# A change to a kernel

A Trainium2 kernel in raw Bass. Each change is traced through the code before it is run; then its result is given, and at the end why.

## The inputs

The reference program's inputs, by name, type and shape:

~~~text
x: float32 [12500, 96]
src: int32 [200000]
dst: int32 [200000]
edge_attr_96: float32 [200000, 96]
L0_gnn_Wq: float32 [96, 96]
L0_gnn_bq: float32 [96]
L0_gnn_Wk: float32 [96, 96]
L0_gnn_bk: float32 [96]
L0_gnn_We: float32 [96, 96]
L0_gnn_be: float32 [96]
L0_gnn_Wv: float32 [96, 96]
L0_gnn_bv: float32 [96]
L1_gnn_Wl: float32 [96, 96]
L1_gnn_bl: float32 [96]
L1_gnn_Wr: float32 [96, 96]
L1_gnn_gamma: float32 [96]
L1_gnn_beta: float32 [96]
~~~

## The kernel

This version passes the check below. Parts that the changes do not touch are left out, as marked.

~~~python
from contextlib import ExitStack
import concourse.bass as bass
from concourse import mybir
F32 = mybir.dt.float32
BF16 = mybir.dt.bfloat16
I32 = mybir.dt.int32
I16 = mybir.dt.int16
ALU = mybir.AluOpType
ACT = mybir.ActivationFunctionType
AX_X = mybir.AxisListType.X
P = 128
HEADS = 8
PARTS = 3
WIN = P // PARTS
ROWS_W = WIN * PARTS
TILES = 4
ROWS = P * TILES
RING = 4
EPS = 1e-5
Z_EPS = 1e-6
CLIP = 5.0
ROUND = 1.5 * 2.0 ** 23
def graph_attention_then_sage_kernel(nc, x, src, dst, edge_attr_t, Wq, bq, Wk, bk, We, be, Wv, bv,
                                     Wl, bl, Wr, gamma, beta, out):
    N, D = x.shape
    E = src.shape[0]
    DH = D // HEADS
    KV = 2 * D
    KVQ = 3 * D
    MSG = D + HEADS
    NB = -(-(-(-E // ROWS)) // RING) * RING
    RINGS = NB // RING
    G = -(-N // ROWS)
    NT = G * TILES
    NPAD = G * ROWS
    FULL = N // P
    REST = N - FULL * P
    USED = -(-N // P)
    LASTB = NB - RING
    STRIDE = (RINGS - 2) // (G - 1)
    BPG = STRIDE * RING
    LATE = RING - 1
    QCH = NB // 4
    WHOLE = E // ROWS
    assert G % 2 == 1 and NB % 4 == 0 and QCH <= P and WHOLE > 3 * QCH and N + WIN <= NPAD and N < 2 ** 15
    assert RINGS - 2 == STRIDE * (G - 1)
    def start_of(b):
        return min(b * ROWS, E - ROWS) if isinstance(b, int) else b * ROWS
    def only_repeats(b):
        return isinstance(b, int) and repeated_partitions(b) == P
    def gathers(k, w, j):
        return w * sum(not only_repeats(b) for b in range(k, NB, RING)) + (j + 1)
    def repeated_partitions(b):
        return min(max(b * ROWS - (E - ROWS), 0), ROWS) // TILES
    kv_tab = nc.dram_tensor("kv_tab", [NPAD, KV], F32, kind="Internal").ap()
    q_tab = nc.dram_tensor("q_tab", [NPAD * PARTS, D], BF16, kind="Internal").ap()
    rel_tab = nc.dram_tensor("rel_tab", [NB, ROWS], I16, kind="Internal").ap()
    h1_tab = nc.dram_tensor("h1_tab", [NPAD, D], F32, kind="Internal").ap()
    def node_rows(table, g):
        return table[bass.ds(g * ROWS, ROWS), :].rearrange("(t p) f -> p t f", p=P)
    def edges(vec, b):
        return vec[bass.ds(start_of(b), ROWS)]
    with ExitStack() as ctx:
        def sb(name, shape, dt=F32):
            return ctx.enter_context(nc.sbuf_tensor(name, shape, dt))
        def sem(name):
            return ctx.enter_context(nc.semaphore(name))
        x_sb = sb("x_sb", [P, NT, D])
# ... lines 69 to 91 left out
        def setup_only(columns):
            taken[0] += columns
            return h_flat[:, taken[0] - columns:taken[0]]
# ... lines 95 to 136 left out
        psum = ctx.enter_context(nc.psum_tensor("psum", [P, 8, 512], F32))
# ... lines 138 to 143 left out
        s_x = sem("s_x")
# ... lines 145 to 166 left out
        s_sum_step = sem("s_sum_step")
# ... lines 168 to 237 left out
        CONSTS = 13
        PADDED, IOTAS, IDENTITY, ONE, ONE_ROWS, CLEARED = 1, 4, 6, 9, 13, 14
        X_FIRST, X_LOADS = 3, 4
        def passes(eng):
            eng.wait_ge(s_base, 1)
            return eng.value_load(passes_i[0:1, 0:1], min_val=1, max_val=N // WIN + 1)
        def base_of(eng, b, w):
            first = eng.value_load(base_i[0:1, bass.ds(b, 1)], min_val=0, max_val=N - 1)
            node = first + w * WIN
            return (node + (node > N) * (N - node)).with_bounds(min_val=0, max_val=N)
        def orderly(eng):
            eng.wait_ge(s_base, 1)
            return eng.value_load(orderly_i[0:1, 0:1], min_val=0, max_val=1)
        def edge_steps(eng, w, step, in_order=None, midway=(), behind=()):
            def one(b, k, j):
                step(b, k, w * NB + b, w * RINGS + j,
                     isinstance(b, int) and b == 0, isinstance(b, int) and b == NB - 1, j)
            def rings(g, i0, i1):
                with eng.Fori(i0, i1) as i:
                    j = i + (g * STRIDE + 1)
                    for k in range(RING):
                        one(j * RING + k, k, j)
            def between(stages, g):
                due = [(late, fn) for late, fn in stages if not (isinstance(g, int) and g < late)]
                if due:
                    with eng.If(in_order == 1):
                        for late, fn in due:
                            fn(g - late)
            def group_rings(g):
                if any(not (isinstance(g, int) and g < late) for late, fn in midway):
                    rings(g, 0, STRIDE // 2)
                    between(midway, g)
                    rings(g, STRIDE // 2, STRIDE)
                else:
                    rings(g, 0, STRIDE)
                between(behind, g)
# ... lines 274 to 304 left out
        def added(g, turns):
            return turns * NB + 2 if turns is not None else g * BPG + (BPG + LATE + 2)
        def node_stages(eng, *stages):
            depth = max(behind for behind, fn in stages)
            start = max(2, depth + depth % 2)
            rounds = (G - start) // 2
            def apart(s):
                for behind, fn in stages:
                    if 0 <= s - behind < G:
                        fn(s - behind, (s - behind) % 2, (s - behind) // 2)
            for s in range(start):
                apart(s)
            with eng.Fori(0, rounds) as r:
                for s in (start, start + 1):
                    for behind, fn in stages:
                        fn(r * 2 + (s - behind), (s - behind) % 2, r + (s - behind) // 2)
            for s in range(start + 2 * rounds, G + depth):
                apart(s)
        def stores(k):
            return 16 * ((G + 1 - k) // 2 + 1)
        def used_rows(g, t):
            return min(max(N - g * ROWS - t * P, 0), P)
        def is_last(g):
            return isinstance(g, int) and g == G - 1
        def group(g):
            return bass.ds(g * TILES, TILES)
        block = ctx.enter_context(nc.Block())
        @block.sync
        def _(sp):
# ... lines 334 to 365 left out
            def store_tables(g, k, j):
                sp.wait_ge(s_kvq_out, g + 3)
                sp.dma_start(node_rows(kv_tab, g), kvq_out[:, k, :, 0:KV]).then_inc(s_kvst[k], 16)
                sp.wait_ge(s_qlow, g + 3)
                sp.dma_start(q_tab[bass.ds(g * ROWS * PARTS, ROWS * PARTS), :]
                             .rearrange("(t p s) f -> p t (s f)", p=P, s=PARTS),
                             q_out[:, k, :, :, :].rearrange("p t s f -> p t (s f)")).then_inc(s_qst[k], 16)
            node_stages(sp, (0, store_tables))
            with sp.Fori(0, passes(sp)) as w:
                def load(b, k, n, turn, first, last, j):
# ... lines 376 to 393 left out
                def load1(b, k, n, turn, first, last, j):
                    if only_repeats(b):
                        return
                    sp.wait_ge(s_agg1, n + 1)
                    sp.dma_start(idx[:, k, :], edges(src, b).rearrange("(p t) -> p t", t=TILES)).then_inc(s_idx1[k], 16)
                def load_own(g):
                    sp.wait_ge(s_h1st, 16 * (G + 1))
                    sp.wait_ge(s_own_ps, g + 1)
                    sp.sem_inc(s_gate, 1)
                    sp.dma_start(normed[:, 0, :, :], node_rows(h1_tab, g)).then_inc(s_own_ld, 16)
                edge_steps(sp, w, load1, in_order, midway=[(0, load_own)])
            other_groups(sp, in_order, [(-1, load_own)])
            def store_out(g, k, j):
                sp.wait_ge(s_o, g + 1)
                if is_last(g):
                    for t in range(TILES):
                        rows = used_rows(g, t)
                        if rows:
                            at = g * ROWS + t * P
                            sp.dma_start(out[at:at + rows, :], h_sb[0:rows, g * TILES + t, :]).then_inc(s_out, 16)
                else:
                    sp.dma_start(node_rows(out, g), h_sb[:, group(g), :]).then_inc(s_out, 16)
            node_stages(sp, (0, store_out))
            sp.wait_ge(s_out, 16 * (G - 1 + USED - (G - 1) * TILES))
        @block.gpsimd
        def _(pool):
            def made(ins, count=[0]):
                ins.then_inc(s_pool, 1)
                count[0] += 1
                pool.wait_ge(s_pool, count[0])
# ... lines 424 to 438 left out
            def third_part(g, k, j):
                pool.wait_ge(s_qmid, g + 1)
                pool.sem_inc(s_gate, 1)
                pool.tensor_tensor(q_out[:, k, :, 2, :], q_rest[:, k, :, :], q_out[:, k, :, 1, :],
                                   ALU.subtract).then_inc(s_qlow, 1)
            node_stages(pool, (0, third_part))
            for k in range(2):
                pool.wait_ge(s_kvst[k], stores(k))
            with pool.Fori(0, passes(pool)) as w:
                def gather(b, k, n, turn, first, last, j):
                    if only_repeats(b):
                        return
                    pool.wait_ge(s_idx[k], gathers(k, w, j) * 16)
                    pool.sem_inc(s_gate, 1)
                    pool.wait_ge(s_msg, n + 1)
                    pool.sem_inc(s_gate, 1)
                    for t in range(TILES):
                        pool.indirect_dma_start(
                            out=kv_slot[k][:, t, :], out_offset=None, in_=kv_tab[:, :],
                            in_offset=bass.IndirectOffsetOnAxis(ap=idx[:, k, t:t + 1], axis=0)).then_inc(s_kv[k], 16)
                edge_steps(pool, w, gather)
            pool.wait_ge(s_acc0, 1)
            for k in range(RING):
                pool.memset(h1_slot[k][:, :, D:D + 1], 1.0).then_inc(s_ones_col, 1)
                pool.wait_ge(s_ones_col, k + 1)
            pool.wait_ge(s_h1st, 16 * (G + 1))
            with pool.Fori(0, passes(pool)) as w:
                def gather1(b, k, n, turn, first, last, j):
                    if only_repeats(b):
                        return
                    pool.wait_ge(s_idx1[k], gathers(k, w, j) * 16)
                    pool.sem_inc(s_gate, 1)
                    for t in range(TILES):
                        pool.indirect_dma_start(
                            out=h1_slot[k][:, t, 0:D], out_offset=None, in_=h1_tab[:, :],
                            in_offset=bass.IndirectOffsetOnAxis(ap=idx[:, k, t:t + 1], axis=0)).then_inc(s_h1g[k], 16)
                edge_steps(pool, w, gather1)
            pool.wait_ge(s_shift, 1)
            def shift(g, k, j):
                rows = h_sb[:, group(g), :]
                pool.wait_ge(s_scaled, g + 1)
                pool.sem_inc(s_gate, 1)
                pool.tensor_tensor(rows, rows, shift_b[:, :].unsqueeze(1).to_broadcast([P, TILES, D]),
                                   ALU.add).then_inc(s_shifted, 1)
            node_stages(pool, (0, shift))
        @block.tensor
        def _(pe):
            pe.wait_ge(s_pool, ONE_ROWS)
            pe.wait_ge(s_diag, 8)
            for c in range(4):
                part = slice(c * QCH, (c + 1) * QCH)
                pe.matmul(bank[2][0:1, part], ones[0:QCH, 0:1], diag_mn[0:QCH, part], start=True, stop=True)
                mm = pe.matmul(bank[3][0:1, part], ones[0:QCH, 0:1], diag_mx[0:QCH, part], start=True, stop=True)
            mm.then_inc(s_bc, 1)
            pe.wait_ge(s_rel_f, 4)
            for c in range(4):
                turned = rel_f[0:QCH, c, :].rearrange("q (p t) -> q t p", t=TILES)
                for t in range(TILES):
                    mm = pe.transpose(bank[4 + c][:, t * QCH:(t + 1) * QCH], turned[:, t, :], ident[0:QCH, 0:QCH])
            mm.then_inc(s_rel_t, 1)
            pe.wait_ge(s_const, 16 * CONSTS)
            pe.transpose(bank[0][0:D, 0:D], wl_in[:, :], ident[0:D, 0:D])
            pe.transpose(bank[0][0:D, P:P + D], wr_in[:, :], ident[0:D, 0:D]).then_inc(s_wt, 1)
            def turn_normed(g, k, j):
                pe.wait_ge(s_normed, g + 1)
                pe.wait_ge(s_kvq_out, g + 1)
                for t in range(TILES):
                    mm = pe.transpose(node_banks[k][0:D, t, KVQ:KVQ + P], normed[:, k, t, :], ident[:, :])
                mm.then_inc(s_ht_ps, 1)
            def project(k, tiles):
                for t in tiles:
                    mm = pe.matmul(node_banks[k][:, t, 0:KVQ], h_t[:, k, t * P:(t + 1) * P], wkvq[:, :],
                                   start=True, stop=True)
                return mm
            def project_most(g, k, j):
                pe.wait_ge(s_ht, g + 3)
                project(k, range(TILES - 1))
            def project_last(g, k, j):
                project(k, [TILES - 1]).then_inc(s_kvq, 1)
            pe.wait_ge(s_wt_sb, 1)
            pe.wait_ge(s_wq, 1)
            pe.wait_ge(s_base, 1)
            node_stages(pe, (1, project_most), (0, turn_normed), (1, project_last))
            pe.wait_ge(s_kvq_out, G + 2)
            turns, in_order = passes(pe), orderly(pe)
            def turn_sums(g):
                pe.wait_ge(s_mst, g + 1)
                pe.wait_ge(s_hout, g + 1)
                for t in range(TILES):
                    mm = pe.transpose(b_node[:, t * MSG:(t + 1) * MSG], acc_stage[0:MSG, t * P:(t + 1) * P],
                                      ident[0:MSG, 0:MSG])
                mm.then_inc(s_mt, 1)
            with pe.Fori(0, turns) as w:
                def aggregate(k, n):
                    pe.wait_ge(s_msg, n + 1 + RING)
                    pe.wait_ge(s_acc, n + 1)
                    for t in range(TILES):
                        mm = pe.matmul(b_agg[k % 2][0:MSG, 0:WIN], msg[:, k % 2, t, :], sel[:, k % 2, t, :],
                                       start=(t == 0), stop=(t == TILES - 1))
                    mm.then_inc(s_agg, 1)
                def step(b, k, n, turn, first, last, j):
                    edge = ea_t[:, k, :].rearrange("c (p t) -> c t p", t=TILES)
                    pe.wait_ge(s_ea[k], (turn + 1) * 16)
                    pe.wait_ge(s_kqe, n + 1)
                    for t in range(TILES):
                        mm = pe.matmul(b_e[k % 2][:, t * D:(t + 1) * D], edge[:, t, :], we[:, :],
                                       start=True, stop=True)
                    mm.then_inc(s_e, 1)
                    pe.wait_ge(s_qwin[k], (turn + 1) * 16)
                    pe.wait_ge(s_sel_t, n + 1)
                    pe.wait_ge(s_kq, n + RING - 1)
                    for t in range(TILES):
                        mm = pe.matmul(b_q[k % 2][:, t * D:(t + 1) * D], sel_t[:, k % 2, t, :], q_win[:, k, :],
                                       start=True, stop=True)
                    mm.then_inc(s_q, 1)
                    if not first:
                        aggregate((k - 1) % RING, n - 1)
                    if last:
                        aggregate(k, n)
                edge_steps(pe, w, step, in_order, midway=[(1, turn_sums)])
            other_groups(pe, in_order, [(0, turn_sums)])
            def own_product(g):
                pe.wait_ge(s_own_ld, g * 16 + 16)
                pe.wait_ge(s_own_t, g + 1)
                for t in range(TILES):
                    mm = pe.transpose(b_own_t[0:D, t * P:(t + 1) * P], normed[:, 0, t, :], ident[:, :])
                mm.then_inc(s_own_ps, 1)
                pe.wait_ge(s_own_t, g + 2)
                pe.wait_ge(s_hh, g + 1)
                for t in range(TILES):
                    mm = pe.matmul(b_own[:, t * D:(t + 1) * D], h_t[:, 0, t * P:(t + 1) * P], wr[:, :],
                                   start=True, stop=True)
                mm.then_inc(s_own_lin, 1)
            def neighbour_product(g):
                pe.wait_ge(s_fst, g + 1)
                pe.wait_ge(s_hh, g + 1)
                for t in range(TILES):
                    mm = pe.matmul(b_neigh[:, t * (D + 1):(t + 1) * (D + 1)], acc_stage[0:D + 1, t * P:(t + 1) * P], wl[:, :],
                                   start=True, stop=True)
                mm.then_inc(s_lin, 1)
                if not is_last(g):
                    with pe.If(g == 0):
                        pe.wait_ge(s_hh, 2)
                        pe.matmul(b_first[:, 0:TILES * D], ones[:, :], h_sb[:, group(0), :], start=True,
                                  stop=True).then_inc(s_first, 1)
            def sum_group(g):
                pe.wait_ge(s_hc, g + 1)
                pe.wait_ge(s_fsq, g + 1)
                if is_last(g):
                    for t in range(TILES):
                        rows = used_rows(g, t)
                        if rows:
                            at = slice(t * D, (t + 1) * D)
                            pe.matmul(b_sum[:, at], ones[0:rows, :], h_sb[0:rows, g * TILES + t, :],
                                      start=False, stop=True, skip_group_check=True)
                            mm = pe.matmul(b_sum_sq[:, at], ones[0:rows, :], node_squares[0:rows, t, :],
                                           start=False, stop=True, skip_group_check=True)
                else:
                    pe.matmul(b_sum[:, 0:TILES * D], ones[:, :], h_sb[:, group(g), :],
                              start=False, stop=False, skip_group_check=True)
                    mm = pe.matmul(b_sum_sq[:, 0:TILES * D], ones[:, :], node_squares, start=False, stop=False,
                                   skip_group_check=True)
                mm.then_inc(s_stat, 1)
            pe.wait_ge(s_ones_col, RING)
            pe.wait_ge(s_zero_ps, 1)
            with pe.Fori(0, turns) as w:
                def step1(b, k, n, turn, first, last, j):
                    if not only_repeats(b):
                        pe.wait_ge(s_h1g[k], gathers(k, w, j) * (16 * TILES))
                    pe.wait_ge(s_sel1, n + 3)
                    pe.wait_ge(s_acc1, n + 1)
                    for t in range(TILES):
                        mm = pe.matmul(b_agg[k % 2][0:D + 1, 0:WIN], h1_slot[k][:, t, :], sel[:, k % 2, t, :],
                                       start=(t == 0), stop=(t == TILES - 1))
                    mm.then_inc(s_agg1, 1)
                edge_steps(pe, w, step1, in_order, midway=[(0, own_product)], behind=[(0, neighbour_product), (1, sum_group)])
            other_groups(pe, in_order, [(-1, own_product), (0, neighbour_product), (1, sum_group)])
        @block.scalar
        def _(act):
            def deviation(k):
                return nc.scalar.activation(node_sq[:, k, :], node_sq[:, k, :], ACT.Sqrt, bias=eps[:, 0:1], scale=1.0 / D)
            act.wait_ge(s_const, 16 * CONSTS)
            nc.scalar.mul(wkvq[:, KV:KVQ], wkvq[:, KV:KVQ], float(DH) ** -0.5).then_inc(s_wq, 1)
            act.wait_ge(s_pool, ONE)
            def root(g, k, j):
                act.wait_ge(s_sqsum, g + 1)
                deviation(k).then_inc(s_std, 1)
            def rows_out(g, k, j):
                act.wait_ge(s_kvq, g + 3)
                act.wait_ge(s_kvst[k], (j + 1) * 16)
                act.wait_ge(s_qrest, g + 1)
                nc.scalar.copy(kvq_out[:, k, :, :], node_banks[k][:, :, 0:KVQ]).then_inc(s_kvq_out, 1)
            def square(g, k, j):
                act.wait_ge(s_cent, g + 1)
                nc.scalar.activation(squares[:, k, :, :], centred[:, k, :, :], ACT.Square).then_inc(s_sq, 1)
            def cut_off(g, k, j):
                act.wait_ge(s_ht_ps, g + 3)
                act.wait_ge(s_kvq, g + 1)
                nc.scalar.activation(h_t[0:D, k, :].rearrange("f (t p) -> f t p", p=P),
                                     node_banks[k][0:D, :, KVQ:KVQ + P], ACT.Relu).then_inc(s_ht, 1)
            def second_part(g, k, j):
                act.wait_ge(s_qrest, g + 3)
                nc.scalar.copy(q_out[:, k, :, 1, :], q_rest[:, k, :, :]).then_inc(s_qmid, 1)
            node_stages(act, (1, root), (3, rows_out), (0, square), (4, second_part), (1, cut_off))
            turns, in_order = passes(act), orderly(act)
            def stage_sums(g, turns=None):
                columns = acc[:, bass.ds(g * ROWS, ROWS)]
                act.wait_ge(s_acc, added(g, turns))
                act.wait_ge(s_mt, g + 1)
                act.sem_inc(s_gate, 1)
                nc.scalar.copy(acc_stage[0:MSG, :], columns).then_inc(s_mst, 1)
                act.wait_ge(s_mst, g + 1)
                act.sem_inc(s_gate, 1)
                nc.scalar.copy(columns, zero[0:MSG, :].to_broadcast([MSG, ROWS])).then_inc(s_clear, 1)
            def normalise(g):
                act.wait_ge(s_msq_step, g * 2 + 2)
                deviation(0).then_inc(s_mstd, 1)
                act.wait_ge(s_mrstd, g + 1)
                act.wait_ge(s_h1st, g * 16 + 16)
                for t in range(TILES):
                    made = nc.scalar.activation(normed[:, 0, t, :], centred[:, 0, t, :], ACT.Relu, scale=node_r[:, 0, t:t + 1])
                made.then_inc(s_h1, 1)
                act.wait_ge(s_h1, g + 2)
                nc.scalar.dma_start(node_rows(h1_tab, g), normed[:, 0, :, :]).then_inc(s_h1st, 16)
            with act.Fori(0, turns) as w:
                def step(b, k, n, turn, first, last, j):
                    act.wait_ge(s_clip, n + 1)
                    act.wait_ge(s_agg, n + 1)
                    nc.scalar.activation(msg[:, k % 2, :, D:MSG], score[:, :].rearrange("p (t h) -> p t h", h=HEADS),
                                         ACT.Exp).then_inc(s_exp, 1)
                edge_steps(act, w, step, in_order, midway=[(2, normalise)], behind=[(0, stage_sums)])
            other_groups(act, in_order, [(0, lambda g: stage_sums(g, turns)), (1, normalise)])
            def own_transposed(g):
                act.wait_ge(s_own_ps, g + 2)
                act.wait_ge(s_own_lin, g + 1)
                nc.scalar.copy(h_t[0:D, 0, :], b_own_t[0:D, :]).then_inc(s_own_t, 1)
            def stage_and_square(g, turns=None):
                act.wait_ge(s_acc1, added(g, turns))
                act.wait_ge(s_lin, g + 1)
                act.sem_inc(s_gate, 1)
                nc.scalar.copy(acc_stage[0:D + 1, :], acc[0:D + 1, bass.ds(g * ROWS, ROWS)]).then_inc(s_fst, 1)
                act.wait_ge(s_hc, g + 1)
                act.wait_ge(s_stat, g + 1)
                act.sem_inc(s_gate, 1)
                nc.scalar.activation(node_squares, h_sb[:, group(g), :], ACT.Square).then_inc(s_fsq, 1)
            with act.Fori(0, turns) as w:
                edge_steps(act, w, lambda b, k, n, turn, first, last, j: None, in_order,
                           midway=[(0, own_transposed)], behind=[(0, stage_and_square)])
            other_groups(act, in_order, [(-1, own_transposed), (0, lambda g: stage_and_square(g, turns))])
            act.wait_ge(s_var, 1)
            nc.scalar.activation(scale_b[:, :], scale_b[:, :], ACT.Sqrt, bias=eps[:, 0:1]).then_inc(s_bstd, 1)
        @block.vector
        def _(dve):
            def per_node(v):
                return v.unsqueeze(2).to_broadcast([P, TILES, D])
            def per_feature(v):
                return v.unsqueeze(1).to_broadcast([P, TILES, D])
            def counted(s_step, before):
                count = [0]
                def step(ins):
                    count[0] += 1
                    ins.then_inc(s_step, 1)
                    dve.wait_ge(s_step, before + count[0])
                return step
            def spread(rows, k, own_step, done):
                own_step(nc.vector.reduce_sum(node_sum[:, k, :], rows, AX_X))
                dve.sem_inc(s_gate, 1)
                nc.vector.scalar_tensor_tensor(out=centred[:, k, :, :], in0=per_node(node_sum[:, k, :]), scalar=-1.0 / D,
                                               in1=rows, op0=ALU.mult, op1=ALU.add).then_inc(done, 1)
            step = counted(s_win_step, 0)
            dve.wait_ge(s_dst_nat, 16 * (2 + NB - WHOLE))
            step(nc.vector.tensor_reduce(col_mn[0:QCH, :], dst_nat[0:QCH, :, :], AX_X, ALU.min))
            step(nc.vector.tensor_reduce(col_mx[0:QCH, :], dst_nat[0:QCH, :, :], AX_X, ALU.max))
            dve.wait_ge(s_pool, IDENTITY)
            for c in range(4):
                for diag, col in ((diag_mn, col_mn), (diag_mx, col_mx)):
                    nc.vector.tensor_scalar(diag[0:QCH, c * QCH:(c + 1) * QCH], ident[0:QCH, 0:QCH], col[0:QCH, c:c + 1],
                                            None, ALU.mult).then_inc(s_diag, 1)
            for c in range(4):
                nc.vector.tensor_scalar(rel_f[0:QCH, c, :], dst_nat[0:QCH, c, :], col_mn[0:QCH, c:c + 1],
                                        None, ALU.subtract).then_inc(s_rel_f, 1)
            dve.wait_ge(s_rel_f, 4)
            nc.vector.tensor_copy(rel_nat[0:QCH, :, :], rel_f[0:QCH, :, :]).then_inc(s_rel, 1)
            step(nc.vector.tensor_copy(iota_p, iota_pi))
            step(nc.vector.tensor_scalar(third, iota_p, (PARTS - 1) / 2.0, 1.0 / PARTS, ALU.subtract, ALU.mult))
            step(nc.vector.tensor_scalar(third, third, ROUND, None, ALU.add))
            step(nc.vector.tensor_scalar(row_node[:, :], third, ROUND, -float(WIN), ALU.subtract, ALU.add))
            nc.vector.tensor_copy(iota_w[:, :], iota_i[:, :])
            dve.wait_ge(s_bc, 1)
            step(nc.vector.tensor_copy(base_r, bank[2][0:1, 0:NB]))
            step(nc.vector.tensor_tensor(span_r, bank[3][0:1, 0:NB], base_r, ALU.subtract))
            step(nc.vector.tensor_reduce(span_m, span_r, AX_X, ALU.max))
            step(nc.vector.tensor_scalar(span_m, span_m, (WIN - 1) / 2.0, 1.0 / WIN, ALU.subtract, ALU.mult))
            step(nc.vector.tensor_scalar(span_m, span_m, ROUND, None, ALU.add))
            step(nc.vector.tensor_scalar(span_m, span_m, ROUND, 1.0, ALU.subtract, ALU.add))
            step(nc.vector.tensor_copy(passes_i[0:1, :], span_m))
            step(nc.vector.tensor_tensor(early[:, LATE:NB], due_i[:, 0:NB - LATE], base_r[:, LATE:NB], ALU.is_gt))
            step(nc.vector.tensor_reduce(early_m, early[:, LATE:NB], AX_X, ALU.max))
            step(nc.vector.tensor_tensor(early_m, early_m, span_m, ALU.add))
            nc.vector.tensor_scalar(orderly_i[0:1, :], early_m, 1.0, None, ALU.is_equal)
            dve.wait_ge(s_rel_t, 1)
            for c in range(4):
                step(nc.vector.tensor_scalar(dst_rel0[:, c * QCH:(c + 1) * QCH, :].rearrange("p q t -> p t q"),
                                             bank[4 + c][:, 0:TILES * QCH].rearrange("p (t q) -> p t q", t=TILES),
                                             float(WIN), None, ALU.add))
            for b in range(WHOLE, NB):
                rep = repeated_partitions(b)
                if rep:
                    step(nc.vector.memset(dst_rel0[0:rep, b, :], -1.0))
            step(nc.vector.tensor_copy(dst_rel[:, :, :], dst_rel0[:, :, :]))
            nc.vector.tensor_copy(base_i[0:1, :], base_r).then_inc(s_base, 1)
            dve.wait_ge(s_wt, 1)
            dve.wait_ge(s_pool, ONE_ROWS)
            nc.vector.tensor_copy(wl[0:D, 0:D], bank[0][0:D, 0:D])
            nc.vector.tensor_copy(wr[0:D, :], bank[0][0:D, P:P + D]).then_inc(s_wt_sb, 1)
            def sum_squares(g, k, j):
                dve.wait_ge(s_sq, g + 1)
                nc.vector.reduce_sum(node_sq[:, k, :], squares[:, k, :, :], AX_X).then_inc(s_sqsum, 1)
            def centre(g, k, j):
                if isinstance(g, int) and g == 0:
                    dve.wait_ge(s_x_first, 16)
                if isinstance(g, int) and g == X_FIRST:
                    dve.wait_ge(s_x, 16 * (X_LOADS + 1))
                spread(x_sb[:, group(g), :], k, counted(s_sum_step, g), s_cent)
            def scale(g, k, j):
                dve.wait_ge(s_std, g + 1)
                counted(s_rstd_step, g)(nc.vector.reciprocal(node_r[:, k, :], node_sq[:, k, :]))
                dve.wait_ge(s_ht_ps, g + 1)
                nc.vector.tensor_tensor(normed[:, k, :, :], centred[:, k, :, :], per_node(node_r[:, k, :]),
                                        ALU.mult).then_inc(s_normed, 1)
            def split_q(g, k, j):
                dve.wait_ge(s_kvq_out, g + 3)
                dve.wait_ge(s_qst[k], (j + 1) * 16)
                dve.sem_inc(s_gate, 1)
                nc.vector.tensor_copy(q_out[:, k, :, 0, :], kvq_out[:, k, :, KV:KVQ]).then_inc(s_qhigh, 1)
                dve.wait_ge(s_qhigh, g + 3)
                dve.wait_ge(s_qlow, g + 1)
                nc.vector.tensor_tensor(q_rest[:, k, :, :], kvq_out[:, k, :, KV:KVQ], q_out[:, k, :, 0, :],
                                        ALU.subtract).then_inc(s_qrest, 1)
            node_stages(dve, (1, sum_squares), (0, centre), (1, scale), (4, split_q))
            def move_windows(done, w, turned):
                nc.vector.tensor_scalar(dst_rel[:, :, :], dst_rel[:, :, :], float(WIN), None,
                                        ALU.subtract).then_inc(done, 1)
                if turned:
                    nc.vector.tensor_scalar(row_node[:, :], row_node[:, :], float(WIN), None, ALU.add).then_inc(done, 1)
                dve.wait_ge(done, (w + 1) * (2 if turned else 1))
            def select(b, k):
                return nc.vector.tensor_tensor(
                    sel[:, k % 2, :, :], iota_w[:, :].unsqueeze(1).to_broadcast([P, TILES, WIN]),
                    dst_rel[:, bass.ds(b, 1), :].rearrange("p a t -> p (a t)").unsqueeze(2).to_broadcast([P, TILES, WIN]),
                    ALU.is_equal)
            def add_sums(b, k, w, n, rows, s_from, credit, s_done):
                at = acc[0:rows, bass.ds(base_of(dve, b, w), WIN)]
                dve.wait_ge(s_from, n + 1 + credit)
                dve.wait_ge(s_done, n + 2)
                dve.sem_inc(s_gate, 1)
                nc.vector.tensor_tensor(at, at, b_agg[k % 2][0:rows, 0:WIN], ALU.add).then_inc(s_done, 1)
            dve.wait_ge(s_pool, CLEARED)
            turns, in_order = passes(dve), orderly(dve)
            def add_means(g):
                sums = b_node[:, 0:TILES * MSG].rearrange("p (t f) -> p t f", f=MSG)
                z = rz[:, 0, :].rearrange("p (t h) -> p t h", h=HEADS)
                heads = lambda v: v.rearrange("p t (h d) -> p t h d", h=HEADS)
                rows = x_sb[:, group(g), :]
                own_step = counted(s_z_step, g * 2)
                dve.wait_ge(s_mt, g + 2)
                own_step(nc.vector.tensor_scalar(z, sums[:, :, D:MSG], Z_EPS, None, ALU.add))
                own_step(nc.vector.reciprocal(z, z))
                nc.vector.tensor_tensor(heads(h_out[:, 0, :, :]), heads(sums[:, :, 0:D]),
                                        z.unsqueeze(3).to_broadcast([P, TILES, HEADS, DH]), ALU.mult).then_inc(s_hout, 1)
                dve.wait_ge(s_hout, g + 2)
                dve.sem_inc(s_gate, 1)
                nc.vector.tensor_tensor(rows, rows, h_out[:, 0, :, :], ALU.add).then_inc(s_res, 1)
            def centre1(g):
                rows = x_sb[:, group(g), :]
                dve.wait_ge(s_res, g + 1)
                dve.wait_ge(s_h1, g + 1)
                dve.sem_inc(s_gate, 1)
                spread(rows, 0, counted(s_msum_step, g), s_mcent)
                dve.wait_ge(s_mcent, g + 1)
                own_step = counted(s_msq_step, g * 2)
                own_step(nc.vector.tensor_tensor(node_squares, centred[:, 0, :, :], centred[:, 0, :, :], ALU.mult))
                nc.vector.reduce_sum(node_sq[:, 0, :], node_squares, AX_X).then_inc(s_msq_step, 1)
            def factors(g):
                dve.wait_ge(s_mstd, g + 1)
                nc.vector.reciprocal(node_r[:, 0, :], node_sq[:, 0, :]).then_inc(s_mrstd, 1)
            with dve.Fori(0, turns) as w:
                move_windows(s_pass, w, True)
                def select_t(b, k, n, turn):
                    dve.wait_ge(s_dstrow[k], (turn + 1) * 16)
                    dve.wait_ge(s_q, n + 1)
                    nc.vector.tensor_scalar(sel_t[:, k % 2, :, :], dst_row[:, k, :].rearrange("w (p t) -> w t p", t=TILES),
                                            row_node[0:ROWS_W, 0:1], None, ALU.is_equal).then_inc(s_sel_t, 1)
                def step(b, k, n, turn, first, last, j):
                    if first:
                        select_t(b, k, n, turn)
                    heads = lambda v: v.rearrange("p t (h d) -> p t h d", h=HEADS)
                    p3 = prod[:, :].rearrange("p (t f) -> p t f", f=D)
                    if not only_repeats(b):
                        dve.wait_ge(s_kv[k], gathers(k, w, j) * (16 * TILES))
                    dve.wait_ge(s_q, n + 3)
                    nc.vector.tensor_tensor(p3, kv_slot[k][:, :, 0:D], b_q[k % 2][:, 0:TILES * D]
                                            .rearrange("p (t f) -> p t f", f=D), ALU.mult).then_inc(s_kq, 1)
                    if not last:
                        select_t(b + 1, (k + 1) % RING, n + 1, turn + (k + 1) // RING)
                    dve.wait_ge(s_e, n + 3)
                    dve.wait_ge(s_kq, n + 1 + RING)
                    nc.vector.tensor_tensor(prod[:, :], prod[:, :], b_e[k % 2][:, 0:TILES * D], ALU.mult).then_inc(s_kqe, 1)
                    dve.wait_ge(s_agg, n + 1)
                    dve.sem_inc(s_gate, 1)
                    select(b, k)
                    dve.wait_ge(s_kqe, n + 3)
                    nc.vector.reduce_sum(score[:, :], prod[:, :].rearrange("p (g d) -> p g d", d=DH), AX_X).then_inc(s_dot, 1)
                    if not first:
                        add_sums(b - 1, (k - 1) % RING, w, n - 1, MSG, s_agg, 2, s_acc)
                    dve.wait_ge(s_dot, n + 1)
                    nc.vector.tensor_scalar(score[:, :], score[:, :], -CLIP, CLIP, ALU.max, ALU.min).then_inc(s_clip, 1)
                    dve.wait_ge(s_exp, n + 1)
                    nc.vector.tensor_tensor(heads(msg[:, k % 2, :, 0:D]), heads(kv_slot[k][:, :, D:KV]),
                                            msg[:, k % 2, :, D:MSG].unsqueeze(3).to_broadcast([P, TILES, HEADS, DH]),
                                            ALU.mult).then_inc(s_msg, 1)
                    if last:
                        add_sums(b, k, w, n, MSG, s_agg, 2, s_acc)
                edge_steps(dve, w, step, in_order, midway=[(1, add_means), (2, factors)], behind=[(1, centre1)])
            dve.wait_ge(s_acc, turns * NB + 2)
            nc.vector.tensor_copy(dst_rel[:, :, :], dst_rel0[:, :, :]).then_inc(s_acc0, 1)
            other_groups(dve, in_order, [(0, add_means), (1, centre1), (1, factors)])
            def second_layer(g):
                rows = h_sb[:, group(g), :]
                products = b_neigh[:, 0:TILES * (D + 1)].rearrange("p (t f) -> p t f", f=D + 1)
                own_step = counted(s_deg_step, g * 2)
                dve.wait_ge(s_lin, g + 2)
                own_step(nc.vector.tensor_scalar(node_sum[:, 0, :].unsqueeze(2), products[:, :, D:D + 1], 1.0, None, ALU.max))
                own_step(nc.vector.reciprocal(node_r[:, 0, :], node_sum[:, 0, :]))
                nc.vector.tensor_tensor(centred[:, 0, :, :], products[:, :, 0:D], per_node(node_r[:, 0, :]),
                                        ALU.mult).then_inc(s_neigh, 1)
                dve.wait_ge(s_neigh, g + 1)
                dve.sem_inc(s_gate, 1)
                nc.vector.tensor_tensor(rows, b_own[:, 0:TILES * D].rearrange("p (t f) -> p t f", f=D), centred[:, 0, :, :],
                                        ALU.add).then_inc(s_hh, 1)
                if not is_last(g):
                    with dve.If(g == 0):
                        first_step = counted(s_first_step, 0)
                        dve.wait_ge(s_first, 1)
                        first_step(nc.vector.reduce_sum(first_mean[:, :], over_tiles(b_first), AX_X))
                        first_step(nc.vector.tensor_scalar(first_mean[:, :], first_mean[:, :], 1.0 / ROWS, None, ALU.mult))
                dve.wait_ge(s_hh, g + 2)
                dve.sem_inc(s_gate, 1)
                nc.vector.tensor_tensor(rows, rows, per_feature(first_mean[:, :]), ALU.subtract).then_inc(s_hc, 1)
            def over_tiles(sums):
                return sums[:, 0:TILES * D].rearrange("p (t f) -> p f t", f=D)
            nc.vector.memset(b_sum[:, 0:TILES * D], 0.0)
            nc.vector.memset(b_sum_sq[:, 0:TILES * D], 0.0).then_inc(s_zero_ps, 1)
            dve.wait_ge(s_clear, G)
            with dve.Fori(0, turns) as w:
                move_windows(s_pass1, w, False)
                def step1(b, k, n, turn, first, last, j):
                    dve.wait_ge(s_agg1, n + 3)
                    dve.sem_inc(s_gate, 1)
                    select(b, k).then_inc(s_sel1, 1)
                    if not first:
                        add_sums(b - 1, (k - 1) % RING, w, n - 1, D + 1, s_agg1, RING, s_acc1)
                    if last:
                        add_sums(b, k, w, n, D + 1, s_agg1, RING, s_acc1)
                edge_steps(dve, w, step1, in_order, behind=[(0, second_layer)])
            other_groups(dve, in_order, [(0, second_layer)])
            step = counted(s_bn_step, 0)
            dve.wait_ge(s_stat, G + 1)
            nc.vector.reduce_sum(mean_b[:, :], over_tiles(b_sum), AX_X)
            step(nc.vector.reduce_sum(scale_b[:, :], over_tiles(b_sum_sq), AX_X))
            step(nc.vector.tensor_scalar(mean_b[:, :], mean_b[:, :], 1.0 / N, None, ALU.mult))
            step(nc.vector.tensor_tensor(mean_sq[:, :], mean_b[:, :], mean_b[:, :], ALU.mult))
            nc.vector.scalar_tensor_tensor(out=scale_b[:, :], in0=scale_b[:, :], scalar=1.0 / N, in1=mean_sq[:, :],
                                           op0=ALU.mult, op1=ALU.subtract).then_inc(s_var, 1)
            dve.wait_ge(s_const, 16 * CONSTS)
            dve.wait_ge(s_bstd, 1)
            step(nc.vector.reciprocal(scale_b[:, :], scale_b[:, :]))
            step(nc.vector.tensor_tensor(scale_b[:, :], scale_b[:, :], gamma_b[:, :], ALU.mult))
            step(nc.vector.tensor_tensor(mean_b[:, :], mean_b[:, :], scale_b[:, :], ALU.mult))
            nc.vector.tensor_tensor(shift_b[:, :], beta_b[:, :], mean_b[:, :], ALU.subtract).then_inc(s_shift, 1)
            def scale_h(g, k, j):
                rows = h_sb[:, group(g), :]
                nc.vector.tensor_tensor(rows, rows, per_feature(scale_b[:, :]), ALU.mult).then_inc(s_scaled, 1)
            def finish(g, k, j):
                rows = h_sb[:, group(g), :]
                dve.wait_ge(s_shifted, g + 1)
                dve.sem_inc(s_gate, 1)
                nc.vector.scalar_tensor_tensor(out=rows, in0=rows, scalar=0.0, in1=x_sb[:, group(g), :],
                                               op0=ALU.max, op1=ALU.add).then_inc(s_o, 1)
            node_stages(dve, (0, scale_h), (2, finish))
_INS = ['x', 'src', 'dst', 'edge_attr_96', 'L0_gnn_Wq', 'L0_gnn_bq', 'L0_gnn_Wk', 'L0_gnn_bk', 'L0_gnn_We', 'L0_gnn_be',
        'L0_gnn_Wv', 'L0_gnn_bv', 'L1_gnn_Wl', 'L1_gnn_bl', 'L1_gnn_Wr', 'L1_gnn_gamma', 'L1_gnn_beta']
def kernel(**inputs):
    import numpy as _np
    import concourse.bacc as _bacc
    from concourse import mybir as _mybir
    from concourse.bass_utils import run_bass_kernel_spmd as _run
    nc = _bacc.Bacc("TRN2", target_bir_lowering=False, num_devices=1)
    arrays, args = {}, []
    for name in _INS:
        a = _np.asarray(inputs[name])
        a = _np.ascontiguousarray(a.T if name == 'edge_attr_96' else a)
        arrays[f"in_{name}_dram"] = a
        args.append(nc.dram_tensor(f"in_{name}_dram", a.shape, _mybir.dt.from_np(a.dtype), kind="ExternalInput").ap())
    out = nc.dram_tensor("out_0_dram", arrays["in_x_dram"].shape, _mybir.dt.float32, kind="ExternalOutput").ap()
    graph_attention_then_sage_kernel(nc, *args, out)
    r = _run(nc, [arrays], core_ids=[0])
    return r.results[0]["out_0_dram"]
~~~

## The check

Each version is built for the chip and then run in the instruction-level simulator with its race detector on. The run must end, and the outputs must be finite and agree with the reference within bounds. A version can fail by a data race, a semaphore race, a deadlock, NaN or inf, wrong values, a read of memory that it has not written, or a refusal by the build. The simulator fills memory that was never written with NaN and refuses most reads of bytes that still belong to an earlier tile.

## Change 1, to the kernel above

~~~diff
--- before.py
+++ after.py
@@ -639,7 +639,7 @@
             def second_part(g, k, j):
                 act.wait_ge(s_qrest, g + 3)
                 nc.scalar.copy(q_out[:, k, :, 1, :], q_rest[:, k, :, :]).then_inc(s_qmid, 1)
-            node_stages(act, (1, root), (3, rows_out), (0, square), (4, second_part), (1, cut_off))
+            node_stages(act, (1, root), (3, rows_out), (1, cut_off), (0, square), (3, second_part))
             turns, in_order = passes(act), orderly(act)
             def stage_sums(g, turns=None):
                 columns = acc[:, bass.ds(g * ROWS, ROWS)]
@@ -775,7 +775,7 @@
                 dve.wait_ge(s_qlow, g + 1)
                 nc.vector.tensor_tensor(q_rest[:, k, :, :], kvq_out[:, k, :, KV:KVQ], q_out[:, k, :, 0, :],
                                         ALU.subtract).then_inc(s_qrest, 1)
-            node_stages(dve, (1, sum_squares), (0, centre), (1, scale), (4, split_q))
+            node_stages(dve, (0, centre), (1, sum_squares), (1, scale), (3, split_q))
             def move_windows(done, w, turned):
                 nc.vector.tensor_scalar(dst_rel[:, :, :], dst_rel[:, :, :], float(WIN), None,
                                         ALU.subtract).then_inc(done, 1)
~~~

### Trace

1. Hunk 1 reorders ACT's stages. `cut_off` moves from last to just after `rows_out`, before `square`, and `second_part` goes from lag 4 to lag 3. It touches h_t, node_banks, squares, q_rest, q_out part 1, s_ht, s_sq and s_qmid. Hunk 2 puts DVE's `centre` before `sum_squares` and takes `split_q` from lag 4 to 3. It touches node_sum, centred, node_sq, q_out part 0, q_rest, s_cent, s_sqsum, s_qhigh and s_qrest.

2. Loop bounds. `start = max(2, depth + depth % 2)` gave 4 for depth 4 and gives 4 for depth 3. `rounds = (G - start) // 2` is unchanged, and the tail runs `range(start + 2 * rounds, G + depth)`, now to s = G+2. At G+2, lag 3 gives g = G-1, so every group is still visited. In the loop at s=4, lag 3 gives g = 2r+1, k=1, j=r; at s=5, g = 2r+2, k=0, j=r+1. Both are right. `centre` at g=0 and g=X_FIRST=3 remains in the unrolled steps 0..3, so the two x waits survive.

3. Credits. `s_qlow, g + 3` in the store and `s_qlow, g + 1` in `split_q` imply a starting value of 2, and likewise for s_kvq_out, s_qrest, s_kvq, s_ht and s_ht_ps. `stores(k)` implies 16 on s_kvst. The initial increments themselves are left out, but the hunks do not alter them.

4. Does moving the work close a cycle? At s=0 DVE runs centre(0) and ACT runs square(0). At s=1 DVE runs centre(1), then sum_squares(1-1), which needs square(0). ACT root(0) needs that sum, and scale(0) needs root(0). PE turn_normed(0) needs scale(0) and the s_kvq_out credit. ACT cut_off(0) then needs s_ht_ps >= 3, from turn_normed(0). Only afterwards does square(1) run, and centre(1) has already been issued. Nothing in scale(0) needs square(1).

5. Middle step s=10. ACT is root(9), rows_out(7), cut_off(9), square(10), second_part(7). DVE is centre(10), sum_squares(9), scale(9), split_q(7). rows_out(7) needs project_last(7), at PE step 8, split_q(5), at DVE step 8, and the kv store of group 5. cut_off(9) needs turn_normed(9), which needs scale(9) and rows_out(7), just before it on ACT. PE first needs cut_off(8) for project_most(8); that was ACT step 9. split_q(7) follows scale(9), needs rows_out(7), third_part(5) and the q store of 5. The last two rest on second_part(5), ACT step 8. second_part(7) needs split_q(7), which needs nothing later on ACT. The order is acyclic.

6. Last step s=G+2: rows_out(G-1), split_q(G-1), second_part(G-1). project_last(G-1) came at PE step G. third_part(G-1) and the last stores follow, so the drain completes.

7. Can the earlier centre(10) overwrite centred slot 0 while square(8) reads it? `dve.wait_ge(s_sq, g + 1)` in sum_squares(8), at step 9, already waited for square(8). The other reader, scale(8), precedes on DVE; a reduce_sum with its completion wait on s_sum_step lies between, and queues of VectorE are strict FIFO in the Trainium skill's PSUM page.

8. Squares: square(10) overwrites slot 0, read by sum_squares(8). Root(8), ACT step 9, waited `s_sqsum, g + 1`, so that read is finished. node_sq slot 1: sum_squares(9) writes after scale(7), whose reciprocal was awaited through s_rstd_step. The same-engine read of centred by scale(9) follows s_cent, s_sq, s_sqsum, s_std in a chain, so no bare read-after-write appears.

9. PSUM. cut_off(9) reads node_banks[1]. PE writes those banks in project(9) only after `s_ht, g + 3`, that is after cut_off(9), and in turn_normed(11) only after rows_out(9). turn_normed(9) waited for rows_out(7). Other PE work at this time, project(8), uses node_banks[0], whose next ACT read, rows_out(8), waits s_kvq. No bank is shared between the engines. h_t slot 1 is freed by `s_kvq, g + 1`, project_last(7).

10. With lag 3, split_q(7) writes q_out part 0 and q_rest slot 1. `s_qst[k]` covers the store of 5; `s_qlow` covers third_part(5), which itself waited for second_part(5). kvq_out slot 1 is rewritten by rows_out(9) only after s_qrest and s_kvst. second_part(7) writes part 1 after s_qrest, hence after the store of 5.

11. Each semaphore keeps one incrementing engine and ascending targets. Aliasing in left-out lines is unknown, but the phase exit is unchanged: all groups done, PE held by `s_kvq_out, G + 2`. The riskiest access is the earlier write of centred, closed by the s_sq wait one step before. The forecast is a pass.

Verdict before the run: it passes the check (chance of passing: 90 in 100).

### Result

The version passed the check.

## Why change 1 passed

A near version failed with a data race:

~~~text
RaceCondition: Single-core race (core 0)
READ(x_sb) without proper synchronization with prior op WRITE(x_sb) that updates s_x to 16, but this READ only waited on s_x >= 0.
Prior Instruction I-101 :  SP DMACopy out=[dt.float32@x_sb_set+1152:[[9600, 128], [96, 22], [1, 96]]] in=[dt.float32@in_x_dram_set+147456:[[384, 32], [12288, 22], [1, 384]]] queue=qSPDynamicHW mode=Copy oob_is_err=True cce_op=AluOpType.bypass single_packet=False dst_dge_shape=(262144, 4, 384, 22, 1048576, 32, 0, 1) ant_dge_precooked=False  update:S[s_x]+=16
[cut]
~~~

From that version to this one:

~~~diff
--- before.py
+++ after.py
@@ -640,5 +640,5 @@
                 act.wait_ge(s_qrest, g + 3)
                 nc.scalar.copy(q_out[:, k, :, 1, :], q_rest[:, k, :, :]).then_inc(s_qmid, 1)
-            node_stages(act, (1, root), (2, rows_out), (0, square), (1, cut_off), (2, second_part))
+            node_stages(act, (1, root), (3, rows_out), (1, cut_off), (0, square), (3, second_part))
             turns, in_order = passes(act), orderly(act)
             def stage_sums(g, turns=None):
@@ -776,5 +776,5 @@
                 nc.vector.tensor_tensor(q_rest[:, k, :, :], kvq_out[:, k, :, KV:KVQ], q_out[:, k, :, 0, :],
                                         ALU.subtract).then_inc(s_qrest, 1)
-            node_stages(dve, (1, sum_squares), (0, centre), (1, scale), (2, split_q))
+            node_stages(dve, (0, centre), (1, sum_squares), (1, scale), (3, split_q))
             def move_windows(done, w, turned):
                 nc.vector.tensor_scalar(dst_rel[:, :, :], dst_rel[:, :, :], float(WIN), None,
~~~

The easiest place to break is the unrolled prologue. `centre` waits for x only under `isinstance(g, int) and g == 0` and `isinstance(g, int) and g == X_FIRST`, with `X_FIRST, X_LOADS = 3, 4`. So group 3 must be visited by a Python integer.

`node_stages` takes `start = max(2, depth + depth % 2)` and runs `apart(s)` for s below start. With deepest lag 3, start is 4, so `centre` at lag 0 gets g = 0, 1, 2, 3 as integers and `dve.wait_ge(s_x, 16 * (X_LOADS + 1))` is emitted.

In the near version `split_q` had lag 2, so depth is 2 and start is 2. Groups 0 and 1 are integers; group 3 is reached inside `eng.Fori(0, rounds)`, where `g` is an expression and the wait is never emitted, provided the loop covers it. The message agrees: a READ of x_sb "only waited on s_x >= 0" after a DMA that sets s_x to 16. The reader is not named; likely it is `centre`. Both `node_stages` calls differ; the one that decides it is the DVE call, whose deepest lag, that of `split_q`, is 2 against 3. The rule comes from the code, confirmed by the message.

On a chip. No chip run of this version is shown, and a pass in the simulator leaves that open.

The trace in hindsight. The forecast was right. Step 2 decided it: start stays 4 and "`centre` at g=0 and g=X_FIRST=3 remains in the unrolled steps 0..3, so the two x waits survive". The near run confirms that this was the exposed place. Step 11 names another access, centred, as riskiest; that ranking missed the x wait, although step 2 had closed it. Step 3 rested on left-out initial increments, and step 11 left aliasing open; the pass settles both for the simulator only. One clause of step 11 is false as written: "Each semaphore keeps one incrementing engine" does not hold for `s_gate`, which `sp`, `pool`, `act` and `dve` all raise with `sem_inc(s_gate, 1)`; no printed line waits on it, so the forecast does not suffer.

To carry over. When a change alters the deepest lag of a software-pipelined stage list, recompute how many trips are unrolled, and check that each wait guarded by `isinstance(g, int)` is still reached with an integer.
